# A change to a kernel

A Trainium2 kernel in raw Bass. Each change is traced through the code before it is run; then its result is given, and at the end why.

## The inputs

From the reference program:

~~~python
kernel_name = 'mk_dlrm_tower_d1_rec_r8_6db859'
~~~

The reference program's inputs, by name, type and shape:

~~~text
dense_ctx: float32 [1024, 16]
ids: int32 [1024, 24]
tbl_0: float32 [125000, 16]
tbl_1: float32 [1000, 16]
tbl_2: float32 [1000, 16]
tbl_3: float32 [1000, 16]
tbl_4: float32 [12500, 16]
tbl_5: float32 [12500, 16]
tbl_6: float32 [1250, 16]
tbl_7: float32 [1250, 16]
tbl_8: float32 [1250, 16]
tbl_9: float32 [125000, 16]
tbl_10: float32 [125000, 16]
tbl_11: float32 [12500, 16]
tbl_12: float32 [1250, 16]
tbl_13: float32 [12500, 16]
tbl_14: float32 [12500, 16]
tbl_15: float32 [1250, 16]
tbl_16: float32 [1250, 16]
tbl_17: float32 [1000, 16]
tbl_18: float32 [1250, 16]
tbl_19: float32 [125000, 16]
tbl_20: float32 [1000, 16]
tbl_21: float32 [12500, 16]
tbl_22: float32 [1250, 16]
tbl_23: float32 [125000, 16]
W_top1: float32 [208, 512]
b_top1: float32 [512]
W_top2: float32 [512, 256]
b_top2: float32 [256]
W_top3: float32 [256, 1]
L0_rec_W0: float32 [576, 64]
L0_rec_W1: float32 [1536, 64]
L0_rec_W2: float32 [1536, 64]
~~~

## The kernel

This version passes the check below.

~~~python
from contextlib import ExitStack
import concourse.bass as bass
from concourse import mybir
ALU = mybir.AluOpType
ACT = mybir.ActivationFunctionType
F32 = mybir.dt.float32
BF16 = mybir.dt.bfloat16
I32 = mybir.dt.int32
AX_X = mybir.AxisListType.X
B, F, D, H = 1024, 24, 16, 64
N_TABLES = F
DENSE = 16
TOP1, TOP2 = 512, 256
P = 128
NBLK = B // P
HS = P // 2
NU = 2 * NBLK
DH = D // 2
NT = DH * HS
FP = 2
NC = F // FP
GRP = 8
NG = HS // GRP
GC = F + 1
SHIFTS = [[1, 2, 3, 4, 5], [6, 7, 8, 9, 10], [11, 0, 12]]
ROWS0 = [F * len(s) for s in SHIFTS]
BOTH = [ROWS0[0], ROWS0[1], F]
R0 = ROWS0[0]
NPART = 3
FR = NPART * F
SEL1 = 0
SEL0 = SEL1 + NC * P
SELT = SEL0 + 4 * R0
IDENT = SELT + F
MASK = IDENT + P
N_CONST = MASK + GRP
ORDER = ["c0", "c1", "c2", "c3", "c4", "c5", "a", "b0", "c6", "b1", "b2", "c7", "c8", "c9", "c10", "c11"]
GROUPS = [["c1", "c2"], ["c4", "c5"], ["c7", "c8"], ["c10", "c11"]]
SPREAD = [w for group in GROUPS for w in group]
LAST = [w for w in ORDER if w[0] == "c"]
HEAD = ["a", "b0", "b1", "b2"]
def numbers(order):
    return {w: n for n, w in enumerate(w for w in order if w != "a")}
def ring_numbers(order):
    return {w: n for n, w in enumerate(w for w in order if w not in SPREAD)}
NUMBER, RING = numbers(ORDER), ring_numbers(ORDER)
NZ = 5
LAG = 3
def cin_tower(nc, t, out):
    with ExitStack() as ctx:
        def sb(name, shape, dt=F32):
            return ctx.enter_context(nc.sbuf_tensor(name, shape, dt))
        def sem(name):
            return ctx.enter_context(nc.semaphore(name))
        ids_sb = sb("ids_sb", [P, NBLK * F], I32)
        idx = sb("idx", [P, F], I32)
        emb = sb("emb", [P, F, D])
        consts = sb("consts", [P, N_CONST])
        sel = sb("sel", [P, MASK], BF16)
        parts = sb("parts", [P, D, NPART, F], BF16)
        rest = sb("rest", [P, F, D])
        xp = sb("xp", [FR, P, D], BF16)
        a0 = sb("a0", [P, 2, NT])
        x1 = sb("x1", [P, 2, 2, NT])
        ab = sb("ab", [P, len(SPREAD), 2 * NT])
        prod = sb("prod", [P, NZ, 2, NT])
        x2 = sb("x2", [P, HS, D])
        x2t = sb("x2t", [P, NG, P])
        bd = sb("bd", [P, NG, 2, GRP, GC])
        gram = sb("gram", [P, NC + 1, 2, HS])
        z1h = sb("z1h", [P, 2, HS])
        z3b = sb("z3b", [H, 2, HS])
        za = sb("za", [P, 2, NBLK * HS])
        zb = sb("zb", [H + DENSE, 2, NBLK * HS])
        w0 = sb("w0", [P, 3, H])
        w0t = sb("w0t", [P, 3, H])
        w1 = sb("w1", [P, NC, H])
        w2 = sb("w2", [P, NC, H])
        wt1a = sb("wt1a", [P, TOP1])
        wt1b = sb("wt1b", [H + DENSE, TOP1])
        wt2 = sb("wt2", [P, TOP1 // P, TOP2])
        wt3 = sb("wt3", [P, TOP2 // P])
        bt1 = sb("bt1", [P, TOP1 // P])
        bt2 = sb("bt2", [P, TOP2 // P])
        dense = sb("dense", [P, NBLK, DENSE])
        h1 = sb("h1", [P, TOP1 // P, 2, NBLK * HS])
        h2 = sb("h2", [P, TOP2 // P, 2, NBLK * HS])
        y = sb("y", [1, P, NBLK])
        ps = ctx.enter_context(nc.psum_tensor("ps", [P, 8, 512], F32))
        X1B, X2B, M0, M1 = 4, 5, 6, 7
        ids_loaded = sem("ids_loaded")
        consts_loaded = sem("consts_loaded")
        cin_loaded = sem("cin_loaded")
        dense_loaded = sem("dense_loaded")
        top_loaded = sem("top_loaded")
        idx_ready = sem("idx_ready")
        gathered = sem("gathered")
        sel_ready = sem("sel_ready")
        w0_ready = sem("w0_ready")
        bd_ones = sem("bd_ones")
        high_split = sem("high_split")
        rest_ready = sem("rest_ready")
        mid_split = sem("mid_split")
        low_split = sem("low_split")
        xp_ready = sem("xp_ready")
        xp_copied = sem("xp_copied")
        filled = sem("filled")
        a0_copied = sem("a0_copied")
        x0_stored = sem("x0_stored")
        spread = [sem(f"spread_{n}") for n in range(len(GROUPS))]
        multiplied = sem("multiplied")
        summed = sem("summed")
        x1_copied = sem("x1_copied")
        z1_reduced = sem("z1_reduced")
        z1_added = sem("z1_added")
        x2_copied = sem("x2_copied")
        x0t_ready = sem("x0t_ready")
        bd_built = sem("bd_built")
        x2t_ready = sem("x2t_ready")
        x2t_copied = sem("x2t_copied")
        gram_ready = sem("gram_ready")
        gram_copied = sem("gram_copied")
        z2_copied = sem("z2_copied")
        z3_ready = sem("z3_ready")
        z3b_copied = sem("z3b_copied")
        z3_added = sem("z3_added")
        dense_turned = sem("dense_turned")
        dense_copied = sem("dense_copied")
        h1_ready = sem("h1_ready")
        h1_copied = sem("h1_copied")
        h2_ready = sem("h2_ready")
        h2_copied = sem("h2_copied")
        y_ready = sem("y_ready")
        y_copied = sem("y_copied")
        stored = sem("stored")
        ident = consts[:, IDENT:IDENT + P]
        mask = consts[:, MASK:MASK + GRP]
        def fills_before(u):
            return len(HEAD) + len(RING) * u
        def products_before(u):
            return len(HEAD) - 1 + len(NUMBER) * u
        def slot(r):
            return 2 * (r % 2)
        block = ctx.enter_context(nc.Block())
        @block.sync
        def _(sp):
            sp.dma_start(ids_sb[:, :], t["ids"].rearrange("(s k) f -> s (k f)", k=NBLK)).then_inc(ids_loaded, 16)
            sp.dma_start(consts[:, :], t["consts"]).then_inc(consts_loaded, 16)
            for j, w in ((0, w0), (1, w0t)):
                sp.dma_start(w[0:R0, 0:2, :], t["W0_pairs"][j, 0:2 * R0, :].rearrange("(c r) o -> r c o", c=2)
                             ).then_inc(cin_loaded, 16)
                sp.dma_start(w[0:ROWS0[2], 2, :], t["W0_pairs"][j, 2 * R0:2 * R0 + ROWS0[2], :]
                             ).then_inc(cin_loaded, 16)
            sp.dma_start(w1[:, :, :], t["L0_rec_W1"].rearrange("(c r) o -> r c o", r=P)).then_inc(cin_loaded, 16)
            sp.dma_start(w2[:, :, :], t["L0_rec_W2"].rearrange("(c r) o -> r c o", r=P)).then_inc(cin_loaded, 16)
            sp.dma_start(dense[:, :, :], t["dense_ctx"].rearrange("(s k) c -> s k c", k=NBLK)).then_inc(dense_loaded, 16)
            for rows, src in ((slice(0, H), H), (slice(H, P), 0)):
                sp.dma_start(wt1a[rows, :], t["W_top1"][src:src + H, :]).then_inc(top_loaded, 16)
            sp.dma_start(wt1b[:, :], t["W_top1"][P:P + H + DENSE, :]).then_inc(top_loaded, 16)
            sp.dma_start(wt2[:, :, :], t["W_top2"].rearrange("(r c) m -> r c m", r=P)).then_inc(top_loaded, 16)
            sp.dma_start(wt3[:, :], t["W_top3"].rearrange("(r c) m -> r (c m)", r=P)).then_inc(top_loaded, 16)
            sp.dma_start(bt1[:, :], t["b_top1"].rearrange("(r c) -> r c", r=P)).then_inc(top_loaded, 16)
            sp.dma_start(bt2[:, :], t["b_top2"].rearrange("(r c) -> r c", r=P)).then_inc(top_loaded, 16)
            def spread_x0(u, par, first=False):
                sp.wait_ge(a0_copied, u + 1)
                sp.dma_start(t["x0d"][par, :, :, :].rearrange("c f n -> (c f) n"), a0[0:F, :, :].rearrange("f p n -> f (p n)")).then_inc(x0_stored, 16)
                sp.wait_ge(x0_stored, 16 * u + 16)
                for n, group in enumerate(GROUPS):
                    if not first and n > 0:
                        sp.wait_ge(multiplied, products_before(u - 1) + NUMBER[group[-1]] + 1)
                    j, c = SPREAD.index(group[0]), int(group[0][1:])
                    for f2 in range(FP):
                        sp.dma_start(ab[H * f2:H * f2 + H, j:j + len(group), :],
                                     t["x0d"][par:par + 1, c:c + len(group), f2, :].to_broadcast([H, len(group), 2 * NT])
                                     ).then_inc(spread[n], 16)
            spread_x0(0, 0, first=True)
            with sp.Fori(0, NBLK - 1) as i:
                spread_x0(2 * i + 1, 1)
                spread_x0(2 * i + 2, 0)
            spread_x0(NU - 1, 1)
            sp.wait_ge(y_copied, 2)
            sp.dma_start(out.rearrange("(a s) k -> a (s k)", a=1), y[:, :, :].rearrange("a s k -> a (s k)")
                         ).then_inc(stored, 16)
            sp.wait_ge(stored, 16)
        N_CIN, N_TOP = 6 * 16, 7 * 16
        @block.gpsimd
        def _(pool):
            def gather():
                for f in range(F):
                    pool.indirect_dma_start(emb[:, f, :], None, t[f"tbl_{f}"],
                                            bass.IndirectOffsetOnAxis(ap=idx[:, f:f + 1], axis=0)
                                            ).then_inc(gathered, 16)
            pool.wait_ge(ids_loaded, 16)
            pool.tensor_copy(idx[:, :], ids_sb[:, 0:F]).then_inc(idx_ready, 1)
            pool.wait_ge(idx_ready, 1)
            with pool.Fori(0, NBLK - 1) as k:
                gather()
                pool.wait_ge(low_split, k + 1)
                pool.tensor_copy(idx[:, :], ids_sb[:, bass.ds(k * F + F, F)]).then_inc(idx_ready, 1)
                pool.wait_ge(idx_ready, k + 2)
            gather()
        @block.scalar
        def _(act):
            def split_high(k):
                act.wait_ge(gathered, (k + 1) * (16 * F))
                act.wait_ge(xp_ready, 2 * k)
                nc.scalar.activation(parts[:, :, 0, :], emb[:, :, :].rearrange("s f d -> s d f"),
                                     ACT.Copy).then_inc(high_split, 1)
            def split_mid(k):
                act.wait_ge(rest_ready, k + 1)
                nc.scalar.activation(parts[:, :, 1, :], rest[:, :, :].rearrange("s f d -> s d f"),
                                     ACT.Copy).then_inc(mid_split, 1)
            def copy_xp(k, h):
                act.wait_ge(xp_ready, 2 * k + h + 1)
                nc.scalar.activation(xp[:, :, DH * h:DH * h + DH].rearrange("r s d -> r d s"),
                                     ps[0:FR, M1, :].bitcast(BF16).rearrange("r (d s) -> r d s", s=P),
                                     ACT.Copy).then_inc(xp_copied, 1)
            def copy_a0(u, n, r):
                act.wait_ge(filled, n + 1)
                s = slot(r)
                nc.scalar.activation(a0[0:R0, :, :], ps[0:R0, s:s + 2, :], ACT.Copy).then_inc(a0_copied, 1)
            def copy_x1(u, par, head=False):
                act.wait_ge(summed, products_before(u - 1) + NUMBER["b2"] + 1 if not head else 3)
                for twice in range(2):
                    for p in range(2):
                        ins = nc.scalar.activation(x1[HS * twice:HS * twice + H, par, p, :],
                                                   ps[HS * p:HS * p + H, X1B, :], ACT.Copy)
                ins.then_inc(x1_copied, 1)
            def copy_x2(u, h, last=False):
                act.wait_ge(summed, products_before(u) + (NC if last else len(NUMBER)))
                nc.scalar.activation(x2[:, :, DH * h:DH * h + DH], ps[:, X2B, :].rearrange("r (s d) -> r s d", d=DH),
                                     ACT.Copy).then_inc(x2_copied, 1)
            def build_bd(k):
                act.wait_ge(x0t_ready, k + 1)
                for j in range(GRP):
                    ins = nc.scalar.activation(bd[:, :, :, j, 0:F].rearrange("r g p f -> r (g p) f"),
                                               ps[:, M0, 0:NG * 2 * F].rearrange("r (a f) -> r a f", f=F),
                                               ACT.Copy, scale=mask[:, j:j + 1])
                ins.then_inc(bd_built, 1)
            def copy_x2t(k, j):
                act.wait_ge(x2t_ready, 2 * k + j + 1)
                nc.scalar.activation(x2t[:, 4 * j:4 * j + 4, :].rearrange("r g c -> r (g c)"), ps[:, M0 + j, :],
                                     ACT.Copy).then_inc(x2t_copied, 1)
            def copy_gram(k, j):
                act.wait_ge(gram_ready, 4 * k + j + 1)
                n = 2 * GRP
                for p in range(2):
                    g = ps[HS * p:HS * p + H, M0 + j % 2, 0:n * GC].rearrange("r (s f) -> r s f", f=GC)
                    for f2 in range(FP):
                        ins = nc.scalar.activation(
                            gram[H * f2:H * f2 + H, 0:NC + 1 - f2, p, n * j:n * j + n].rearrange("r f s -> r s f"),
                            g[:, :, f2:GC:FP], ACT.Copy)
                ins.then_inc(gram_copied, 1)
            def copy_z2(k):
                act.wait_ge(gram_copied, 4 * k + 4)
                nc.scalar.activation(za[0:H, :, bass.ds(k * HS, HS)], gram[0:H, NC, :, :], ACT.Copy
                                     ).then_inc(z2_copied, 1)
            def copy_z3b(k):
                act.wait_ge(z3_ready, k + 1)
                nc.scalar.activation(z3b[:, :, :].rearrange("o p s -> o (p s)"), ps[H:P, M0, 0:P], ACT.Copy
                                     ).then_inc(z3b_copied, 1)
            act.wait_ge(consts_loaded, 16)
            act.wait_ge(dense_turned, 1)
            for p in range(2):
                ins = nc.scalar.activation(
                    zb[H:H + DENSE, p, :].rearrange("c (k s) -> c k s", s=HS),
                    ps[0:DENSE, X1B:X1B + 2, :].rearrange("c b (k s) -> c (b k) s", s=P)[:, :, HS * p:HS * p + HS],
                    ACT.Copy)
            ins.then_inc(dense_copied, 1)
            split_high(0)
            split_mid(0)
            copy_xp(0, 0)
            copy_a0(0, 0, 0)
            copy_x1(0, 0, head=True)
            def odd_step(u, k, last=False):
                if not last:
                    split_high(k + 1)
                copy_x2(u - 1, 0)
                if not last:
                    split_mid(k + 1)
                    copy_xp(k + 1, 0)
                    copy_a0(u + 1, fills_before(u) + RING["a"], RING["a"])
                build_bd(k)
                if not last:
                    copy_x1(u + 1, 0)
            def even_step(u, k, first=False):
                if not first:
                    copy_x2(u - 1, 1)
                copy_xp(k, 1)
                if not first:
                    copy_x2t(k - 1, 0)
                    copy_x2t(k - 1, 1)
                copy_a0(u + 1, fills_before(u) + RING["a"], RING["a"])
                if not first:
                    for j in range(4):
                        copy_gram(k - 1, j)
                copy_x1(u + 1, 1)
                if not first:
                    copy_z2(k - 1)
                    copy_z3b(k - 1)
            even_step(0, 0, first=True)
            with act.Fori(0, NBLK - 1) as i:
                odd_step(2 * i + 1, i)
                even_step(2 * i + 2, i + 1)
            odd_step(NU - 1, NBLK - 1, last=True)
            copy_x2(NU - 1, 1, last=True)
            for j in range(2):
                copy_x2t(NBLK - 1, j)
            for j in range(4):
                copy_gram(NBLK - 1, j)
            copy_z2(NBLK - 1)
            copy_z3b(NBLK - 1)
            act.wait_ge(top_loaded, N_TOP)
            for m in range(TOP1 // P):
                act.wait_ge(h1_ready, m + 1)
                for p in range(2):
                    ins = nc.scalar.activation(h1[:, m, p, :], ps[:, 2 * m + p, :], ACT.Relu, bias=bt1[:, m:m + 1])
                ins.then_inc(h1_copied, 1)
            for m in range(TOP2 // P):
                act.wait_ge(h2_ready, m + 1)
                for p in range(2):
                    ins = nc.scalar.activation(h2[:, m, p, :], ps[:, 2 * m + p, :], ACT.Relu, bias=bt2[:, m:m + 1])
                ins.then_inc(h2_copied, 1)
            for p in range(2):
                act.wait_ge(y_ready, p + 1)
                nc.scalar.activation(y[:, HS * p:HS * p + HS, :],
                                     ps[0:1, 4 + p, :].rearrange("a (k s) -> a s k", k=NBLK),
                                     ACT.Copy).then_inc(y_copied, 1)
        @block.vector
        def _(dve):
            def split_rest(k):
                dve.wait_ge(high_split, k + 1)
                nc.vector.tensor_tensor(rest[:, :, :].rearrange("s f d -> s d f"),
                                        emb[:, :, :].rearrange("s f d -> s d f"), parts[:, :, 0, :],
                                        ALU.subtract).then_inc(rest_ready, 1)
            def split_low(k):
                dve.wait_ge(mid_split, k + 1)
                nc.vector.tensor_tensor(parts[:, :, 2, :], rest[:, :, :].rearrange("s f d -> s d f"),
                                        parts[:, :, 1, :], ALU.subtract).then_inc(low_split, 1)
            def multiply(what, u, par, n, r, fills, products, shift=0):
                if what in SPREAD:
                    group = [what in g for g in GROUPS].index(True)
                    dve.wait_ge(spread[group], 32 * u + 32)
                    x0 = ab[:, SPREAD.index(what), :].rearrange("r (p n) -> r p n", p=2)
                else:
                    dve.wait_ge(filled, fills + r + 1)
                    x0 = ps[:, slot(r):slot(r) + 2, :]
                if not isinstance(products, int) or products + n >= NZ:
                    dve.wait_ge(summed, products + n - NZ + 1)
                rows = P if what[0] == "c" else ROWS0[int(what[1])]
                other = x1[0:rows, par, :, :] if what[0] == "c" else a0[0:rows, :, :]
                nc.vector.tensor_tensor(prod[0:rows, (n + shift) % NZ, :, :], x0[0:rows], other, ALU.mult
                                        ).then_inc(multiplied, 1)
            def reduce_z1(u, h):
                dve.wait_ge(x1_copied, u + 1)
                nc.vector.tensor_reduce(z1h[:, h, :], ps[:, X1B, :].rearrange("r (s d) -> r s d", d=DH), AX_X, ALU.add
                                        ).then_inc(z1_reduced, 1)
            def add_z1(u, k):
                dve.wait_ge(z1_reduced, u + 1)
                for p in range(2):
                    rows = slice(HS * p, HS * p + H)
                    ins = nc.vector.tensor_tensor(za[H:P, p, bass.ds(k * HS, HS)], z1h[rows, 0, :], z1h[rows, 1, :],
                                                  ALU.add)
                ins.then_inc(z1_added, 1)
            def add_z3(k):
                dve.wait_ge(z3b_copied, k + 1)
                nc.vector.tensor_tensor(zb[0:H, :, bass.ds(k * HS, HS)],
                                        ps[0:H, M0, 0:P].rearrange("o (p s) -> o p s", p=2), z3b[:, :, :],
                                        ALU.add).then_inc(z3_added, 1)
            def step(u, k, par, first=False, last=False):
                order = LAST if last else ORDER
                number, ring = numbers(order), ring_numbers(order)
                for q, what in enumerate(order):
                    if what == "a":
                        continue
                    if what == "c0":
                        dve.wait_ge(x1_copied, u + 1)
                    if what == "b0":
                        dve.wait_ge(a0_copied, u + 2)
                    multiply(what, u, par, number[what], ring.get(what), fills_before(u), products_before(u))
                    if q == 0:
                        reduce_z1(u, par)
                    if q == 0 and par == 1 and not last:
                        split_rest(k + 1)
                    if q == 1 and par == 1 and not last:
                        split_low(k + 1)
                    if q == 3 and par == 1:
                        add_z1(u, k)
                if par == 0 and not first:
                    add_z3(k - 1)
            dve.wait_ge(consts_loaded, 16)
            nc.vector.tensor_copy(sel[:, :], consts[:, 0:MASK]).then_inc(sel_ready, 1)
            nc.vector.tensor_copy(bd[:, :, :, :, F].rearrange("r g p j -> r (g p) j"),
                                  mask.unsqueeze(1).to_broadcast([P, 2 * NG, GRP])).then_inc(bd_ones, 1)
            dve.wait_ge(cin_loaded, N_CIN)
            for c in range(3):
                ins = nc.vector.tensor_tensor(w0[0:BOTH[c], c, :], w0[0:BOTH[c], c, :], w0t[0:BOTH[c], c, :], ALU.add)
            ins.then_inc(w0_ready, 1)
            split_rest(0)
            split_low(0)
            dve.wait_ge(a0_copied, 1)
            for j in range(3):
                multiply(f"b{j}", 0, 0, j, 1 + j, 0, 0, shift=NZ - 3)
            step(0, 0, 0, first=True)
            with dve.Fori(0, NBLK - 1) as i:
                step(2 * i + 1, i, 1)
                step(2 * i + 2, i + 1, 0)
            step(NU - 1, NBLK - 1, 1, last=True)
            add_z3(NBLK - 1)
        @block.tensor
        def _(pe):
            def fill(what, r, h, free):
                s = slot(r)
                if free is not None:
                    pe.wait_ge(*free)
                if what[0] == "c":
                    col, m = SEL1 + int(what[1:]) * P, P
                else:
                    j = 0 if what == "a" else 1 + int(what[1])
                    col, m = SEL0 + j * R0, R0 if what == "a" else ROWS0[j - 1]
                for p in range(2):
                    ins = nc.tensor.matmul(ps[0:m, s + p, :], sel[0:FR, col:col + m],
                                           xp[:, HS * p:HS * p + HS, DH * h:DH * h + DH],
                                           start=True, stop=True)
                ins.then_inc(filled, 1)
            def contract(what, n):
                j = int(what[1:])
                if what[0] == "c":
                    rows, w, bank, end = P, w1[:, j, :], X2B, NC - 1
                else:
                    rows, w, bank, end = ROWS0[j], w0[0:ROWS0[j], j, :], X1B, 2
                for p in range(2):
                    ins = nc.tensor.matmul(ps[HS * p:HS * p + H, bank, :], w, prod[0:rows, n % NZ, p, :],
                                           start=j == 0, stop=j == end)
                ins.then_inc(summed, 1)
            def build_xp(k, h):
                turned = ps[0:FR, M1, :].bitcast(BF16)
                for d in range(DH):
                    ins = nc.tensor.transpose(turned[:, P * d:P * d + P],
                                              parts[:, DH * h + d, :, :].rearrange("s n f -> s (n f)"),
                                              sel[:, IDENT:IDENT + P])
                ins.then_inc(xp_ready, 1)
            def turn_x0(k):
                for g in range(NG):
                    for p in range(2):
                        c = F * (2 * g + p)
                        s = HS * p + GRP * g
                        ins = nc.tensor.matmul(ps[:, M0, c:c + F], xp[:, s:s + GRP, :].rearrange("r s d -> r (s d)"),
                                               sel[0:FR, SELT:SELT + F], start=True, stop=True)
                ins.then_inc(x0t_ready, 1)
            def turn_x2(k, j):
                for g in range(4):
                    gg = 4 * j + g
                    ins = nc.tensor.transpose(ps[:, M0 + j, P * g:P * g + P], x2[:, GRP * gg:GRP * gg + GRP, :].rearrange("r s d -> r (s d)"), ident)
                ins.then_inc(x2t_ready, 1)
            def grams(k, j):
                n = GRP * GC
                for g in range(2):
                    gg = 2 * j + g
                    for p in range(2):
                        ins = nc.tensor.matmul(ps[HS * p:HS * p + H, M0 + j % 2, n * g:n * g + n],
                                               x2t[:, gg, HS * p:HS * p + H],
                                               bd[:, gg, p, :, :].rearrange("r j f -> r (j f)"), start=True, stop=True)
                ins.then_inc(gram_ready, 1)
            def layer3(c0, c1):
                half = NC // 2
                for c in range(c0, c1):
                    for n in range(2):
                        ins = nc.tensor.matmul(ps[H * n:H * n + H, M0, 0:P], w2[:, c + half * n, :],
                                               gram[:, c + half * n, :, :].rearrange("r p s -> r (p s)"),
                                               start=c == 0, stop=c == half - 1)
                if c1 == half:
                    ins.then_inc(z3_ready, 1)
            def gram_extra(k, q, tail=False):
                if q == 3:
                    pe.wait_ge(x2_copied, 2 * k + 2)
                    pe.wait_ge(bd_built, k + 1)
                    turn_x2(k, 0)
                if q == 4:
                    if not tail:
                        pe.wait_ge(xp_copied, 2 * k + 4)
                    turn_x2(k, 1)
                if q == 5:
                    pe.wait_ge(x2t_copied, 2 * k + 1)
                    grams(k, 0)
                if q == 7:
                    pe.wait_ge(x2t_copied, 2 * k + 2)
                    grams(k, 1)
                if q == 8:
                    pe.wait_ge(gram_copied, 4 * k + 1)
                    grams(k, 2)
                if q == 10:
                    pe.wait_ge(gram_copied, 4 * k + 2)
                    grams(k, 3)
                if q == 13:
                    if tail:
                        pe.wait_ge(gram_copied, 4 * k + 4)
                    layer3(0, 3)
                if q == 14:
                    layer3(3, 6)
            def extra(k, par, q, first, last):
                if par == 0:
                    if not first:
                        gram_extra(k - 1, q)
                else:
                    if q == 4 and not last:
                        pe.wait_ge(low_split, k + 2)
                        build_xp(k + 1, 0)
            def step(u, k, par, first=False, last=False):
                order, before = LAST if last else ORDER, HEAD if first else ORDER
                number, ring = numbers(order), ring_numbers(order)
                back = {w: n - len(numbers(before)) for w, n in numbers(before).items()}
                ring_names = list(ring_numbers(before))[-2:] + list(ring)
                names = before[-LAG:] + order
                for q, what in enumerate(order):
                    if q == 13 and par == 0 and not first:
                        pe.wait_ge(gram_copied, 4 * k)
                    waited = None
                    if what in ring:
                        r = ring[what]
                        reader = ring_names[r]
                        if what == "a":
                            pe.wait_ge(xp_copied, 2 * k + 2 + par)
                        if reader == "a":
                            free = (a0_copied, u + 2)
                        else:
                            waited = back[reader] if r < 2 else number[reader]
                            free = (multiplied, products_before(u) + waited + 1)
                        fill(what, r, 1 - par if what[0] != "c" else par, free)
                    old = names[q]
                    if old != "a":
                        n = back[old] if q < LAG else number[old]
                        if n != waited:
                            pe.wait_ge(multiplied, products_before(u) + n + 1)
                        if old == "c0":
                            pe.wait_ge(xp_copied, 2 * k + 1 + par)
                            if par == 0:
                                build_xp(k, 1)
                            else:
                                turn_x0(k)
                            if not first:
                                pe.wait_ge(x2_copied, u)
                        if old == "b0" and q >= LAG:
                            pe.wait_ge(z1_reduced, u + 1)
                        contract(old, n)
                    extra(k, par, q, first, last)
            pe.wait_ge(consts_loaded, 16)
            pe.wait_ge(dense_loaded, 16)
            for k in range(NBLK):
                ins = nc.tensor.transpose(ps[0:DENSE, X1B + k // 4, P * (k % 4):P * (k % 4) + P], dense[:, k, :], ident)
            ins.then_inc(dense_turned, 1)
            pe.wait_ge(sel_ready, 1)
            pe.wait_ge(low_split, 1)
            build_xp(0, 0)
            pe.wait_ge(xp_copied, 1)
            pe.wait_ge(w0_ready, 1)
            pe.wait_ge(cin_loaded, N_CIN)
            pe.wait_ge(bd_ones, 1)
            pe.wait_ge(dense_copied, 1)
            fill("a", 0, 0, None)
            fill("b0", 1, 0, None)
            fill("b1", 2, 0, (a0_copied, 1))
            fill("b2", 3, 0, (multiplied, 1))
            step(0, 0, 0, first=True)
            with pe.Fori(0, NBLK - 1) as i:
                step(2 * i + 1, i, 1)
                step(2 * i + 2, i + 1, 0)
            step(NU - 1, NBLK - 1, 1, last=True)
            done = products_before(NU - 1) + NC
            for n in range(NC - LAG, NC):
                pe.wait_ge(multiplied, done - NC + n + 1)
                contract(f"c{n}", n)
            for q in range(len(ORDER)):
                gram_extra(NBLK - 1, q, tail=True)
            pe.wait_ge(top_loaded, N_TOP)
            pe.wait_ge(z3_added, NBLK)
            pe.wait_ge(z2_copied, NBLK)
            pe.wait_ge(z1_added, NBLK)
            for m in range(TOP1 // P):
                cols = slice(m, TOP1, TOP1 // P)
                for w, x, start in ((wt1a, za, True), (wt1b, zb, False)):
                    for p in range(2):
                        ins = nc.tensor.matmul(ps[:, 2 * m + p, :], w[:, cols], x[:, p, :], start=start, stop=not start)
                ins.then_inc(h1_ready, 1)
            for m in range(TOP2 // P):
                for c in range(TOP1 // P):
                    pe.wait_ge(h1_copied, c + 1)
                    for p in range(2):
                        ins = nc.tensor.matmul(ps[:, 2 * m + p, :], wt2[:, c, m:TOP2:TOP2 // P], h1[:, c, p, :],
                                               start=c == 0, stop=c == TOP1 // P - 1)
                ins.then_inc(h2_ready, 1)
            for p in range(2):
                for c in range(TOP2 // P):
                    pe.wait_ge(h2_copied, c + 1)
                    ins = nc.tensor.matmul(ps[0:1, 4 + p, :], wt3[:, c:c + 1], h2[:, c, p, :],
                                           start=c == 0, stop=c == TOP2 // P - 1)
                ins.then_inc(y_ready, 1)
def selections():
    import numpy as np
    c = np.zeros((P, N_CONST), np.float32)
    for part in range(NPART):
        for f in range(F):
            row = F * part + f
            c[row, SEL1 + f * H:SEL1 + f * H + H] = 1
            for j in range(R0 // F):
                c[row, SEL0 + F * j + f] = 1
            for n, shifts in enumerate(SHIFTS):
                for j, shift in enumerate(shifts):
                    c[row, SEL0 + R0 * (1 + n) + F * j + (f - shift) % F] = 1
            c[row, SELT + f] = 1
    c[:, IDENT:IDENT + P] = np.eye(P)
    c[:, MASK:MASK + GRP] = np.repeat(np.eye(GRP), D, axis=0)
    return c
def pair_rows(w):
    import numpy as np
    w = w.reshape(F, F, H)
    f = np.concatenate([np.arange(F) for s in SHIFTS for _ in s])
    g = np.concatenate([(np.arange(F) + shift) % F for s in SHIFTS for shift in s])
    return np.stack([w[f, g], w[g, f]])
_INS = ["dense_ctx", "ids"] + [f"tbl_{i}" for i in range(N_TABLES)] + [
    "W_top1", "b_top1", "W_top2", "b_top2", "W_top3", "L0_rec_W1", "L0_rec_W2"]
def kernel(**inputs):
    import numpy as _np
    import concourse.bacc as _bacc
    from concourse import mybir as _mybir
    from concourse.bass_utils import run_bass_kernel_spmd as _run
    nc = _bacc.Bacc("TRN2", target_bir_lowering=False, num_devices=1)
    arrays = {name: _np.ascontiguousarray(inputs[name]) for name in _INS}
    arrays["W0_pairs"] = _np.ascontiguousarray(pair_rows(_np.asarray(inputs["L0_rec_W0"])))
    arrays["consts"] = selections()
    tensors = {
        name: nc.dram_tensor(f"in_{name}_dram", a.shape, _mybir.dt.from_np(a.dtype), kind="ExternalInput").ap()
        for name, a in arrays.items()
    }
    tensors["x0d"] = nc.dram_tensor("x0d", (2, NC, FP, 2 * NT), _mybir.dt.float32, kind="Internal").ap()
    out = nc.dram_tensor("out_0_dram", (B, 1), _mybir.dt.float32, kind="ExternalOutput").ap()
    cin_tower(nc, tensors, out)
    r = _run(nc, [{f"in_{name}_dram": a for name, a in arrays.items()}], core_ids=[0])
    return r.results[0]["out_0_dram"]
~~~

## The check

Each version is built for the chip and then run in the instruction-level simulator with its race detector on. The run must end, and the outputs must be finite and agree with the reference within bounds. A version can fail by a data race, a semaphore race, a deadlock, NaN or inf, wrong values, a read of memory that it has not written, or a refusal by the build. The simulator fills memory that was never written with NaN and refuses most reads of bytes that still belong to an earlier tile.

## Change 1, to the kernel above

~~~diff
--- before.py
+++ after.py
@@ -69,9 +69,9 @@
         bd = sb("bd", [P, NG, 2, GRP, GC])
         gram = sb("gram", [P, NC + 1, 2, HS])
         z1h = sb("z1h", [P, 2, HS])
-        z3b = sb("z3b", [H, 2, HS])
-        za = sb("za", [P, 2, NBLK * HS])
-        zb = sb("zb", [H + DENSE, 2, NBLK * HS])
+        z3b = sb("z3b", [H, P])
+        za = sb("za", [P, B])
+        zb = sb("zb", [H + DENSE, B])
         w0 = sb("w0", [P, 3, H])
         w0t = sb("w0t", [P, 3, H])
         w1 = sb("w1", [P, NC, H])
@@ -83,9 +83,9 @@
         bt1 = sb("bt1", [P, TOP1 // P])
         bt2 = sb("bt2", [P, TOP2 // P])
         dense = sb("dense", [P, NBLK, DENSE])
-        h1 = sb("h1", [P, TOP1 // P, 2, NBLK * HS])
-        h2 = sb("h2", [P, TOP2 // P, 2, NBLK * HS])
-        y = sb("y", [1, P, NBLK])
+        h1 = sb("h1", [P, TOP1 // P, B])
+        h2 = sb("h2", [P, TOP2 // P, B])
+        y = sb("y", [P, NBLK])
         ps = ctx.enter_context(nc.psum_tensor("ps", [P, 8, 512], F32))
         X1B, X2B, M0, M1 = 4, 5, 6, 7
         ids_loaded = sem("ids_loaded")
@@ -178,9 +178,8 @@
                 spread_x0(2 * i + 1, 1)
                 spread_x0(2 * i + 2, 0)
             spread_x0(NU - 1, 1)
-            sp.wait_ge(y_copied, 2)
-            sp.dma_start(out.rearrange("(a s) k -> a (s k)", a=1), y[:, :, :].rearrange("a s k -> a (s k)")
-                         ).then_inc(stored, 16)
+            sp.wait_ge(y_copied, 1)
+            sp.dma_start(out.rearrange("(s k) a -> s (k a)", k=NBLK), y[:, :]).then_inc(stored, 16)
             sp.wait_ge(stored, 16)
         N_CIN, N_TOP = 6 * 16, 7 * 16
         @block.gpsimd
@@ -253,20 +252,16 @@
                 ins.then_inc(gram_copied, 1)
             def copy_z2(k):
                 act.wait_ge(gram_copied, 4 * k + 4)
-                nc.scalar.activation(za[0:H, :, bass.ds(k * HS, HS)], gram[0:H, NC, :, :], ACT.Copy
+                nc.scalar.activation(za[0:H, bass.ds(k * P, P)], gram[0:H, NC, :, :].rearrange("o p s -> o (p s)"), ACT.Copy
                                      ).then_inc(z2_copied, 1)
             def copy_z3b(k):
                 act.wait_ge(z3_ready, k + 1)
-                nc.scalar.activation(z3b[:, :, :].rearrange("o p s -> o (p s)"), ps[H:P, M0, 0:P], ACT.Copy
+                nc.scalar.activation(z3b[:, :], ps[H:P, M0, 0:P], ACT.Copy
                                      ).then_inc(z3b_copied, 1)
             act.wait_ge(consts_loaded, 16)
             act.wait_ge(dense_turned, 1)
-            for p in range(2):
-                ins = nc.scalar.activation(
-                    zb[H:H + DENSE, p, :].rearrange("c (k s) -> c k s", s=HS),
-                    ps[0:DENSE, X1B:X1B + 2, :].rearrange("c b (k s) -> c (b k) s", s=P)[:, :, HS * p:HS * p + HS],
-                    ACT.Copy)
-            ins.then_inc(dense_copied, 1)
+            nc.scalar.activation(zb[H:H + DENSE, :], ps[0:DENSE, X1B:X1B + 2, :].rearrange("c b n -> c (b n)"),
+                                 ACT.Copy).then_inc(dense_copied, 1)
             split_high(0)
             split_mid(0)
             copy_xp(0, 0)
@@ -304,28 +299,35 @@
                 even_step(2 * i + 2, i + 1)
             odd_step(NU - 1, NBLK - 1, last=True)
             copy_x2(NU - 1, 1, last=True)
-            for j in range(2):
-                copy_x2t(NBLK - 1, j)
-            for j in range(4):
-                copy_gram(NBLK - 1, j)
+            def relu_h1(half, m):
+                act.wait_ge(h1_ready, half * (TOP1 // P) + m + 1)
+                nc.scalar.activation(h1[:, m, half * 512:half * 512 + 512], ps[:, m, :], ACT.Relu, bias=bt1[:, m:m + 1]
+                                     ).then_inc(h1_copied, 1)
+            def relu_h2(half, m):
+                act.wait_ge(h2_ready, half * (TOP2 // P) + m + 1)
+                nc.scalar.activation(h2[:, m, half * 512:half * 512 + 512], ps[:, X1B + m, :], ACT.Relu,
+                                     bias=bt2[:, m:m + 1]).then_inc(h2_copied, 1)
+            act.wait_ge(top_loaded, N_TOP)
+            relu_h1(0, 0)
+            copy_x2t(NBLK - 1, 0)
+            copy_x2t(NBLK - 1, 1)
+            relu_h1(0, 1)
+            copy_gram(NBLK - 1, 0)
+            copy_gram(NBLK - 1, 1)
+            relu_h1(0, 2)
+            copy_gram(NBLK - 1, 2)
+            copy_gram(NBLK - 1, 3)
+            relu_h1(0, 3)
             copy_z2(NBLK - 1)
             copy_z3b(NBLK - 1)
-            act.wait_ge(top_loaded, N_TOP)
+            for m in range(TOP2 // P):
+                relu_h2(0, m)
             for m in range(TOP1 // P):
-                act.wait_ge(h1_ready, m + 1)
-                for p in range(2):
-                    ins = nc.scalar.activation(h1[:, m, p, :], ps[:, 2 * m + p, :], ACT.Relu, bias=bt1[:, m:m + 1])
-                ins.then_inc(h1_copied, 1)
+                relu_h1(1, m)
             for m in range(TOP2 // P):
-                act.wait_ge(h2_ready, m + 1)
-                for p in range(2):
-                    ins = nc.scalar.activation(h2[:, m, p, :], ps[:, 2 * m + p, :], ACT.Relu, bias=bt2[:, m:m + 1])
-                ins.then_inc(h2_copied, 1)
-            for p in range(2):
-                act.wait_ge(y_ready, p + 1)
-                nc.scalar.activation(y[:, HS * p:HS * p + HS, :],
-                                     ps[0:1, 4 + p, :].rearrange("a (k s) -> a s k", k=NBLK),
-                                     ACT.Copy).then_inc(y_copied, 1)
+                relu_h2(1, m)
+            act.wait_ge(y_ready, 1)
+            nc.scalar.activation(y[:, :], ps[:, M1, 0:NBLK], ACT.Copy).then_inc(y_copied, 1)
         @block.vector
         def _(dve):
             def split_rest(k):
@@ -359,14 +361,12 @@
                 dve.wait_ge(z1_reduced, u + 1)
                 for p in range(2):
                     rows = slice(HS * p, HS * p + H)
-                    ins = nc.vector.tensor_tensor(za[H:P, p, bass.ds(k * HS, HS)], z1h[rows, 0, :], z1h[rows, 1, :],
+                    ins = nc.vector.tensor_tensor(za[H:P, bass.ds(k * P + HS * p, HS)], z1h[rows, 0, :], z1h[rows, 1, :],
                                                   ALU.add)
                 ins.then_inc(z1_added, 1)
             def add_z3(k):
                 dve.wait_ge(z3b_copied, k + 1)
-                nc.vector.tensor_tensor(zb[0:H, :, bass.ds(k * HS, HS)],
-                                        ps[0:H, M0, 0:P].rearrange("o (p s) -> o p s", p=2), z3b[:, :, :],
-                                        ALU.add).then_inc(z3_added, 1)
+                nc.vector.tensor_tensor(zb[0:H, bass.ds(k * P, P)], ps[0:H, M0, 0:P], z3b[:, :], ALU.add).then_inc(z3_added, 1)
             def step(u, k, par, first=False, last=False):
                 order = LAST if last else ORDER
                 number, ring = numbers(order), ring_numbers(order)
@@ -471,14 +471,13 @@
                                                start=c == 0, stop=c == half - 1)
                 if c1 == half:
                     ins.then_inc(z3_ready, 1)
-            def gram_extra(k, q, tail=False):
+            def gram_extra(k, q):
                 if q == 3:
                     pe.wait_ge(x2_copied, 2 * k + 2)
                     pe.wait_ge(bd_built, k + 1)
                     turn_x2(k, 0)
                 if q == 4:
-                    if not tail:
-                        pe.wait_ge(xp_copied, 2 * k + 4)
+                    pe.wait_ge(xp_copied, 2 * k + 4)
                     turn_x2(k, 1)
                 if q == 5:
                     pe.wait_ge(x2t_copied, 2 * k + 1)
@@ -493,8 +492,6 @@
                     pe.wait_ge(gram_copied, 4 * k + 2)
                     grams(k, 3)
                 if q == 13:
-                    if tail:
-                        pe.wait_ge(gram_copied, 4 * k + 4)
                     layer3(0, 3)
                 if q == 14:
                     layer3(3, 6)
@@ -570,31 +567,64 @@
             for n in range(NC - LAG, NC):
                 pe.wait_ge(multiplied, done - NC + n + 1)
                 contract(f"c{n}", n)
-            for q in range(len(ORDER)):
-                gram_extra(NBLK - 1, q, tail=True)
+            def top1(half, m, parts=(0, 1)):
+                cols = slice(m, TOP1, TOP1 // P)
+                for part in parts:
+                    w, x = ((wt1a, za), (wt1b, zb))[part]
+                    ins = nc.tensor.matmul(ps[:, m, :], w[:, cols], x[:, half * 512:half * 512 + 512],
+                                           start=part == 0, stop=part == 1)
+                if 1 in parts:
+                    ins.then_inc(h1_ready, 1)
+            def top2(half, m):
+                for c in range(TOP1 // P):
+                    pe.wait_ge(h1_copied, half * (TOP1 // P) + c + 1)
+                    ins = nc.tensor.matmul(ps[:, X1B + m, :], wt2[:, c, m:TOP2:TOP2 // P],
+                                           h1[:, c, half * 512:half * 512 + 512],
+                                           start=c == 0, stop=c == TOP1 // P - 1)
+                ins.then_inc(h2_ready, 1)
+            def top3(half):
+                for k in range(NBLK // 2 * half, NBLK // 2 * half + NBLK // 2):
+                    for c in range(TOP2 // P):
+                        ins = nc.tensor.matmul(ps[:, M1, k:k + 1], h2[:, c, P * k:P * k + P], wt3[:, c:c + 1],
+                                               start=c == 0, stop=c == TOP2 // P - 1)
+                return ins
+            last = NBLK - 1
             pe.wait_ge(top_loaded, N_TOP)
+            for z in (z1_added, z2_copied, z3_added):
+                pe.wait_ge(z, last)
+            top1(0, 0)
+            pe.wait_ge(x2_copied, 2 * last + 2)
+            pe.wait_ge(bd_built, last + 1)
+            turn_x2(last, 0)
+            turn_x2(last, 1)
+            top1(0, 1)
+            pe.wait_ge(x2t_copied, 2 * last + 1)
+            grams(last, 0)
+            pe.wait_ge(x2t_copied, 2 * last + 2)
+            grams(last, 1)
+            top1(0, 2)
+            for j in (2, 3):
+                pe.wait_ge(gram_copied, 4 * last + j - 1)
+                grams(last, j)
+            top1(0, 3)
+            pe.wait_ge(gram_copied, 4 * last + 4)
+            layer3(0, NC // 2)
+            top2(0, 0)
+            top2(0, 1)
+            pe.wait_ge(z1_added, NBLK)
+            pe.wait_ge(z2_copied, NBLK)
+            for m in range(TOP1 // P):
+                pe.wait_ge(h1_copied, m + 1)
+                top1(1, m, parts=(0,))
             pe.wait_ge(z3_added, NBLK)
-            pe.wait_ge(z2_copied, NBLK)
-            pe.wait_ge(z1_added, NBLK)
             for m in range(TOP1 // P):
-                cols = slice(m, TOP1, TOP1 // P)
-                for w, x, start in ((wt1a, za, True), (wt1b, zb, False)):
-                    for p in range(2):
-                        ins = nc.tensor.matmul(ps[:, 2 * m + p, :], w[:, cols], x[:, p, :], start=start, stop=not start)
-                ins.then_inc(h1_ready, 1)
+                top1(1, m, parts=(1,))
+            pe.wait_ge(h2_copied, TOP2 // P)
+            top3(0)
             for m in range(TOP2 // P):
-                for c in range(TOP1 // P):
-                    pe.wait_ge(h1_copied, c + 1)
-                    for p in range(2):
-                        ins = nc.tensor.matmul(ps[:, 2 * m + p, :], wt2[:, c, m:TOP2:TOP2 // P], h1[:, c, p, :],
-                                               start=c == 0, stop=c == TOP1 // P - 1)
-                ins.then_inc(h2_ready, 1)
-            for p in range(2):
-                for c in range(TOP2 // P):
-                    pe.wait_ge(h2_copied, c + 1)
-                    ins = nc.tensor.matmul(ps[0:1, 4 + p, :], wt3[:, c:c + 1], h2[:, c, p, :],
-                                           start=c == 0, stop=c == TOP2 // P - 1)
-                ins.then_inc(y_ready, 1)
+                top2(1, m)
+            pe.wait_ge(h2_copied, 2 * (TOP2 // P))
+            top3(1).then_inc(y_ready, 1)
 def selections():
     import numpy as np
     c = np.zeros((P, N_CONST), np.float32)
~~~

### Trace

1. The hunks in order.
 - Allocations: `z3b`, `za`, `zb`, `h1`, `h2` become flat in columns with the same bytes; `y` becomes `[P, NBLK]`.
 - Sync: one `y_copied` wait, and the store reads `y` by partition.
 - Scalar: `copy_z2`, `copy_z3b` and the dense copy are re-indexed. The tail interleaves `relu_h1(0, m)` with the last block's copies, then the second half, then one `y` copy from bank M1.
 - Vector: `add_z1` and `add_z3` write columns `k*P + ...`.
 - Tensor: `tail` is dropped from `gram_extra`; the tail becomes `top1`, `top2`, `top3` over two halves of 512 columns, with `top1` in banks 0-3, `top2` in 4-5, `top3` in 7.

2. Do all writers agree on columns? Sample s of block k should sit at 128k + s. Dense: the transposes put block k at bank `X1B + k // 4`, column `P * (k % 4)`, so the flattened 1024 columns are 128k + s. `copy_z2` flattens `gram[0:H, NC, :, :]` as p*64 + s', which is s. `add_z1` writes at 128k + 64p. `layer3` writes M0 columns (p s), and `add_z3` puts them at 128k. All four agree, for k = 0, 3 and 7 alike.

3. Output order: `top3` uses `h2[:, c, P*k:P*k+P]` as stationary (128 columns) and `wt3[:, c:c+1]` as moving, so partition s of column k holds sample (s, k). `out.rearrange("(s k) a -> s (k a)")` matches the ids and dense loads, which also use s outer, k inner. The shapes [128,8] agree.

4. Does `top3` lose sums by sharing bank M1? Each column's pair c=0 (start), c=1 (stop) finishes before the next column starts. The Trainium skill's PSUM page says that `first_mm` clears bits over the bank, not data, and finished columns accumulate no more. Columns 0-3 survive `top3(1)`.

5. Can `top1(0, 0)` overwrite ring banks 0-3 still being read? Just before it the PE waited for `multiplied` up to `done`, all of step 15. The vector reads of ring slots are complete. The "a" slot was read by `copy_a0`, and the vector queue waited on `a0_copied` in step 14 before its `b0`, so that read precedes too.

6. Does `top1(0, m)` read complete z? It reads columns 0:512, blocks 0-3. The waits are at 7 on `z1_added`, `z2_copied` and `z3_added`, covering blocks 0-6. The concurrent writers are for block 7, columns 896:1024, disjoint. `zb[H:H+DENSE]` was waited through `dense_copied`.

7. Is M0/M1 free for `turn_x2(last, 0)` and `(last, 1)`? M0: `bd_built >= 8` covers `build_bd(7)`, and `z3_added >= 7` covers `add_z3(6)`, which itself followed `copy_z3b(6)`. M1: its readers are `copy_gram(6, 3)`, covered by the q == 13 wait of 28 in step 14, and `copy_xp(7, 1)`, covered by step 15's `xp_copied` wait of 14 + 2 = 16. Dropping `tail` leaves in-loop behaviour alone: k-1 with wait 2(k-1)+4, which is at most 16 for k = 7.

8. Tail handshakes, block 7. Scalar order: h1(0,0), x2t 0, x2t 1, h1(0,1), gram 0, gram 1, h1(0,2), gram 2, gram 3, h1(0,3), z2, z3b. PE order: top1 0, turns 0 and 1, top1 1, wait `x2t_copied` 15, grams 0, wait 16, grams 1, top1 2, wait `gram_copied` 29, grams 2, wait 30, grams 3, top1 3, wait 32, layer3. Every PE wait names a copy earlier in the scalar list than the next relu the PE has yet to feed: 15 and 16 follow h1(0,0), 29 and 30 follow h1(0,1), 32 follows h1(0,2). No cycle. `x2_copied >= 16` is met by copies before `relu_h1(0, 0)`.

9. Bank reuse in those grams: grams 0 (M0) follows x2t copy 0, grams 1 (M1) follows copy 1, grams 2 and 3 follow gram copies 0 and 1, layer3 in M0 follows 32. `layer3(0, 6)` has c1 == half, so `z3_ready` reaches 8 once.

10. Suspicion: `top2(0, 0)` writes X1B while only `z1_added >= 7` has been waited. Could `reduce_z1(15, 1)` still be reading bank 4? On the vector queue, step 15 at q == 3 issues `add_z1`, preceded by `wait_ge(z1_reduced, 16)`; c4 to c11 come after that wait. The PE waited for c11's `multiplied`, so the reduction had completed. `copy_x1(15)` reads X1B too, and `reduce_z1` waited `x1_copied` 16. Closed. Bank X2B: `x2_copied >= 16` covers `copy_x2(15, 1)`.

11. Second half. `top1(1, m, (0,))` waits `h1_copied >= m + 1`, so bank m has been read. Four accumulation groups are then open, one per bank, so no clearing across them. `z1_added` and `z2_copied` at 8, then `z3_added` at 8: `add_z3(7)` needs `copy_z3b(7)`, ahead of `relu_h2(0)` on the scalar queue and fed by layer3, already issued. `h1_ready` goes 5..8, matching `half * 4 + m + 1`. `h2_copied >= 2` comes before `top3(0)` and `top2(1, m)`, so banks 4-5 are free and h2's columns 0:512 written. Scalar `relu_h2(0, m)` precedes `relu_h1(1, m)`, whose inputs do not depend on `h2_copied`. `top2(1)` waits `h1_copied` 5..8 and `h2_ready` reaches 4. `top3(1)` waits 4 and raises `y_ready` to 1.

12. M1 for `top3`: last reader is `copy_gram(7, 3)`, covered by 32. The vector engine's `add_z3(7)` reads M0, another bank. `y` is read after `y_ready`, all 8 columns on all 128 partitions written; `y_copied` reaches 1 and the store follows.

13. Legality and names: no GpSimd or DMA operand in PSUM; matmul outputs are at most 512 fp32 in one bank; the dense copy reads two banks in one instruction, as `copy_a0` also does with its two. In `top1` the argument `parts` shadows the tensor only there; `last` is local and the older functions take it as a parameter. `top3` returns its last matmul, and same-engine matmuls complete in order by the Trainium skill's TensorE page.

14. WAR on `z3b`: `copy_z3b(7)` waits `z3_ready` 8, and the PE waited `z3_added` 7 before it, so `add_z3(6)` has read. `gram` rewriting follows `copy_z3b(6)`'s `z3_ready` wait, so layer3 of block 6 is done.

15. No fault remains. The riskiest access is `top2(0, 0)` into X1B, closed by `dve.wait_ge(z1_reduced, u + 1)` ahead of c11's `multiplied`. The forecast is a pass.

Verdict before the run: it passes the check (chance of passing: 90 in 100).

### Result

The version passed the check.

## Why change 1 passed

A near version failed with a data race:

~~~text
RaceCondition: Single-core race (core 0)
READ(za) without proper synchronization with prior op WRITE(za) which is Activation instruction #356, but this READ is only synchronized with Activation instructions through #355.
Prior Instruction I-536 : ACT Activation wait:S[gram_copied]>=32 out=[dt.float32@za_set+896:[[1024, 64], [1, 128]]] in=[dt.float32@gram_set+1536:[[1664, 64], [1, 128]], 0, 1, 0] func=ActivationFunctionType.Copy  update:S[z2_copied]++1
[cut]
~~~

From that version to this one:

~~~diff
--- before.py
+++ after.py
@@ -591,5 +591,6 @@
             last = NBLK - 1
             pe.wait_ge(top_loaded, N_TOP)
-            pe.wait_ge(z3_added, last)
+            for z in (z1_added, z2_copied, z3_added):
+                pe.wait_ge(z, last)
             top1(0, 0)
             pe.wait_ge(x2_copied, 2 * last + 2)
@@ -611,5 +612,8 @@
             top2(0, 0)
             top2(0, 1)
+            pe.wait_ge(z1_added, NBLK)
+            pe.wait_ge(z2_copied, NBLK)
             for m in range(TOP1 // P):
+                pe.wait_ge(h1_copied, m + 1)
                 top1(1, m, parts=(0,))
             pe.wait_ge(z3_added, NBLK)
~~~

The rule comes from the code: `top1(1, m, parts=(0,))` reads columns 512:1024 of `za`, blocks 4 to 7, and of block 7's two writers `copy_z2(7)` finishes late. `copy_z2(NBLK - 1)` writes rows 0:H at columns 896:1024, after `gram_copied` reaches 32 and, on the scalar queue, after `relu_h1(0, 3)`. `pe.wait_ge(z2_copied, NBLK)` asks for that eighth copy before the read.

The near version lacks that line. Its message names `WRITE(za)` at `za_set+896` over 64 partitions and 128 columns, with `wait:S[gram_copied]>=32` and `update:S[z2_copied]++1`: that is `copy_z2(7)`, instruction #356. The reader is synchronized only through #355, likely `relu_h1(0, 3)`, since `top2(0, 1)` waits `h1_copied` up to 4 and that relu sits just before `copy_z2`. The reader is likely the first matmul of `top1(1, 0, parts=(0,))`, as the message does not print it.

Of the other lines added in that hunk, `h1_copied` at m + 1 is already covered by `top2`'s waits up to 4, and `add_z1(7)` precedes c11's product on the vector queue. First-half reads stop at column 512, so waits at 7 are enough.

The trace in hindsight. The forecast was right. Step 11 decided it, with step 6: the second half reads `za` only after `z1_added` and `z2_copied` at 8, and the first half reads columns clear of block 7. Step 11 gave the deciding `z2_copied` wait half a sentence and did not name `copy_z2(7)` as the write it orders. Step 15 ranked X1B as riskiest, and its closing line does hold. Recounted: 28, 29, 30 and 32 for `gram_copied`, 15 and 16 for `x2t_copied`, 16 for `xp_copied`, 5 to 8 for `h1_ready`. The pass settles the doubts about bank reuse and the handshake order in the simulator; a chip is not run.

To carry over. When a tail is split into halves so that early work overlaps the last block, check for each half which blocks its columns cover, and that the reader's waits cover the writes of those blocks by every engine that writes that buffer.
